# A change to a kernel

A Trainium2 kernel in raw Bass. Each change is traced through the code before it is run; then its result is given, and at the end why.

## The inputs

From the reference program:

~~~python
kernel_name = 'mk_xattn_seq_d2_seqx_r4_8b08bb'
~~~

The reference program's inputs, by name, type and shape:

~~~text
x: float32 [8, 112, 512]
ctx_2048: float32 [8, 375, 512]
mask_BxS2_bf1: bool [8, 375]
L0_xattn_ln1_w: float32 [512]
L0_xattn_ln1_b: float32 [512]
L0_xattn_q_w: float32 [512, 512]
L0_xattn_q_b: float32 [512]
L0_xattn_k_w: float32 [512, 512]
L0_xattn_k_b: float32 [512]
L0_xattn_v_w: float32 [512, 512]
L0_xattn_v_b: float32 [512]
L0_xattn_cproj_w: float32 [512, 512]
L0_xattn_cproj_b: float32 [512]
L0_xattn_ln2_w: float32 [512]
L0_xattn_ln2_b: float32 [512]
L0_xattn_fc_w: float32 [512, 2048]
L0_xattn_fc_b: float32 [2048]
L0_xattn_proj_w: float32 [2048, 512]
L0_xattn_proj_b: float32 [512]
L1_xattn_ln1_scale: float32 [512]
L1_xattn_ln1_offset: float32 [512]
L1_xattn_wq1: float32 [512, 2048]
L1_xattn_bq1: float32 [2048]
L1_xattn_wk1: float32 [512, 2048]
L1_xattn_bk1: float32 [2048]
L1_xattn_wv1: float32 [512, 2048]
L1_xattn_bv1: float32 [2048]
L1_xattn_wo1: float32 [2048, 512]
L1_xattn_bo1: float32 [512]
L1_xattn_bias_k1: float32 [1, 1, 16, 128]
L1_xattn_bias_v1: float32 [1, 1, 16, 128]
L1_xattn_ln2_scale: float32 [512]
L1_xattn_ln2_offset: float32 [512]
L1_xattn_wq2: float32 [512, 2048]
L1_xattn_bq2: float32 [2048]
L1_xattn_wk2: float32 [512, 2048]
L1_xattn_bk2: float32 [2048]
L1_xattn_wv2: float32 [512, 2048]
L1_xattn_bv2: float32 [2048]
L1_xattn_wo2: float32 [2048, 512]
L1_xattn_bo2: float32 [512]
L1_xattn_bias_k2: float32 [1, 1, 16, 128]
L1_xattn_bias_v2: float32 [1, 1, 16, 128]
L1_xattn_ln_mlp_scale: float32 [512]
L1_xattn_ln_mlp_offset: float32 [512]
L1_xattn_w_fc1: float32 [512, 2048]
L1_xattn_b_fc1: float32 [2048]
L1_xattn_w_fc2: float32 [2048, 512]
L1_xattn_b_fc2: float32 [512]
~~~

## The kernel

This version passes the check below. Parts that the changes do not touch are left out, as marked.

~~~python
from contextlib import ExitStack
import concourse.bass as bass
from concourse import mybir
F32 = mybir.dt.float32
F32R = mybir.dt.float32r
U8 = mybir.dt.uint8
ACT = mybir.ActivationFunctionType
ALU = mybir.AluOpType
AX_X = mybir.AxisListType.X
ds = bass.ds
P = 128
NB = 8
LQ = 112
LK = 375
KW = LK + 1
D = 512
DT = D // P
ROWS = NB * LQ
RT = ROWS // P
HALF = ROWS // 2
KEY_TILES = [(0, 128), (128, 128), (256, LK - 256)]
GROUPS = 4
PAIRS = NB // 2
NT = 4
# ... lines 25 to 30 left out
A_L1, B_L1, PER_LAYER = 7, 5, 8
A_M1, B_M1 = A_L1 + 2 * PER_LAYER, B_L1 + 2 * PER_LAYER
N_A, N_B = A_M1 + 4, B_M1 + 4
# ... lines 34 to 40 stand in the diff
    def __init__(self, layer, sub, tile0, unit0, batch0):
# ... lines 42 to 48 stand in the diff
        return self.unit0 + self.sub * (tile - self.tile0)
    def vals(self):
        return [n if i < 2 else n + self.layer for i, (_, n) in enumerate(KEY_TILES)]
class Place:
    def __init__(self, att, a, group, pair, parity, final=False):
        self.att, self.a, self.group, self.pair, self.parity = att, a, group, pair, parity
        self.b = 2 * pair + parity
        self.swap = isinstance(self.b, int) and self.b == NB - 1
        self.final_pair = final
        self.final = final and self.swap
        blocks = a * GROUPS + group
        self.batch = att.batch0 + blocks * NB + self.b
        self.same_parity = att.batch0 // 2 + blocks * PAIRS + pair
# ... lines 62 to 67 stand in the diff
        if self.swap:
            return Place(self.att, self.a, self.group + 1, 0, 0)
        if self.parity:
            return Place(self.att, self.a, self.group, self.pair + 1, 0, self.final_pair)
        return Place(self.att, self.a, self.group, self.pair, 1, self.final_pair)
    def key(self, t):
        if t < NT:
            return self, t
        return None if self.final else (self.next(), t - NT)
# ... lines 77 to 84 left out
    def column(self, kind, t):
        if self.att.layer == 0:
            return kind[0] + t
        return N_CB1 * self.a + kind[1] + NT * self.group + t
ATT0 = Attention(0, SUB0, 0, 0, 0)
ATT1 = Attention(1, 1, NB * NT, NB * NT * SUB0, NB)
def wait(eng, sem, value):
    if isinstance(value, int) and value <= 0:
        return
# ... lines 94 to 100 stand in the diff
            return ctx.enter_context(nc.sbuf_tensor(name, shape, dt))
        def sem(name):
            return ctx.enter_context(nc.semaphore(name))
        ctx_t = sb("ctx_t", [P, DT, NB * KW])
# ... lines 105 to 108 left out
        xk = [sb(f"xk_{s}", [P, 32], F32R) for s in ("hi", "lo")]
        bias_row = sb("bias_row", [P, D])
        mask_u8 = sb("mask_u8", [LQ, NB * LK], U8)
        key_cap = sb("key_cap", [LQ, LK])
        act_t = [sb(f"act_t_{s}", [P, DT, ROWS], F32R) for s in ("hi", "lo")]
        w_raw = [sb(f"w_raw_{s}", [P, DT, D]) for s in "ab"]
        w = [[sb(f"w_{s}_{h}", [P, DT, D], F32R) for h in ("hi", "lo")] for s in "ab"]
        cs = [[sb(f"cs{i}_{h}", [P, DT * CHUNK_MAX], F32R) for h in ("hi", "lo")] for i in range(2)]
        q = [[sb(f"q{i}_{h}", [P, NT * LQ], F32R) for h in ("hi", "lo")] for i in range(2)]
        v = [sb(f"v{i}", [P, 3, D]) for i in range(2)]
# ... lines 119 to 126 stand in the diff
        std = sb("std", [P, RT])
        rstd = sb("rstd", [P, RT])
# ... lines 129 to 135 left out
        ps_t = [bank(f"ps_t{i}") for i in range(2)]
        ps_o = [bank(f"ps_o{i}") for i in range(2)]
        ps_y = [ps_k, ps_v]
        start_in, ctx_in_sem, vecs_in = sem("start_in"), sem("ctx_in"), sem("vecs_in")
        vec_t, vec_ev, vec_split, xv_diff, xv_out = (sem(n) for n in ("vec_t", "vec_ev", "vec_split", "xv_diff", "xv_out"))
# ... lines 141 to 143 left out
        w_lo = [sem(f"w_lo_{s}") for s in "ab"]
        ln_stat, ln_agg, ln_eps, ln_std, ln_rstd, ln_xhat, ln_turn, ln_act, ln_hi, ln_lo = (
            sem("ln_" + n) for n in ("stat", "agg", "eps", "std", "rstd", "xhat", "turn", "act", "hi", "lo"))
        bias_in, bias_add = sem("bias_in"), sem("bias_add")
        q_mm, q_act, q_hi, q_lo = (sem("q_" + n) for n in ("mm", "act", "hi", "lo"))
        q_out = [sem(f"q_out{i}") for i in range(2)]
        q_in = [sem(f"q_in{i}") for i in range(2)]
        cs_hi, cs_lo = sem("cs_hi"), sem("cs_lo")
        k_mm, k_hi, k_lo, k_extra = sem("k_mm"), sem("k_hi"), sem("k_lo"), sem("k_extra")
        v_mm, v_ev = sem("v_mm"), sem("v_ev")
        xv_in = [sem(f"xv_in{i}") for i in range(2)]
        s_mm, s_cap, s_max, s_exp, s_rcp, s_norm = (
# ... lines 156 to 189 stand in the diff
            mlp(1, 2, 4, 15 * RT)
            mlp(1, 3, 4, 16 * RT)
        def batches(eng, att, a, prologue, one_batch):
            def pair(group, p, final=False):
# ... lines 194 to 202 left out
            with eng.Fori(0, GROUPS - 1) as group:
                with eng.Fori(0, PAIRS - 1) as p:
                    pair(group, p)
                pair(group, PAIRS - 1)
# ... lines 207 to 215 stand in the diff
            return col_b if att.layer else col_a
        @block.sync
        def _(sp):
            def load_block(slot, n):
                if not exists(slot, n):
                    return
                wait(sp, w_lo[slot], 4 * n)
                src = (blocks_a, blocks_b)[slot][ds(n, 1)].rearrange("o p f -> (o p) f")
                sp.dma_start(w_raw[slot][:].rearrange("p k n -> p (k n)"), src).then_inc(w_in[slot], 16)
            def ln(e, x0):
                wait(sp, bias_add, RT * e)
                sp.dma_start(bias_row[:], row_bias[ds(e, 1), :].partition_broadcast(P)).then_inc(bias_in, 16)
            def query(layer, a, group, slot, n, step):
                for i in range(2 * NT):
# ... lines 230 to 236 stand in the diff
            def load_q(place):
                wait(sp, s_mm, place.att.units_before(place.tile - NT))
                for s in range(2):
                    src = q_scr[s][ds(place.group, 1), ds(place.b, 1)].rearrange("g b p f -> (g b p) f")
                    sp.dma_start(q[place.parity][s][:].bitcast(F32), src).then_inc(q_in[place.parity], 16)
# ... lines 242 to 245 left out
            def attend(att, a):
# ... lines 247 to 253 left out
                def one_batch(place):
                    after = None if place.final else place.next()
                    if after:
                        load_q(after)
                    if place.swap:
# ... lines 259 to 289 stand in the diff
                if isinstance(fg, int) and m == 1 and fg == 3:
                    for r in range(RT):
                        sp.wait_ge(x_add, x0 + r + 1)
                        sp.dma_start(out[r * P:(r + 1) * P, :], x[:, r, :]).then_inc(stored, 16)
                    sp.wait_ge(stored, 16 * RT)
            sp.dma_start(x[:], x_in.rearrange("(r p) d -> p r d", p=P)).then_inc(start_in, 16)
            sp.dma_start(ident[:], eye).then_inc(vecs_in, 16)
            sp.dma_start(prob[0][0:N_CA, 0:P], vec_a).then_inc(vecs_in, 16)
            sp.dma_start(prob[0][:, P:2 * P], vec_b).then_inc(vecs_in, 16)
            sp.dma_start(prob[0][0:32, 2 * P:3 * P], value_rows).then_inc(vecs_in, 16)
            sp.dma_start(prob[0][0:32, 3 * P:4 * P], value_bias_rows).then_inc(vecs_in, 16)
            sp.dma_start(mask_u8[:], mask_in.partition_broadcast(LQ)).then_inc(vecs_in, 16)
# ... lines 302 to 312 stand in the diff
                pool.wait_ge(bias_in, 16 * e + 16)
# ... lines 314 to 336 stand in the diff
                def one_batch(place):
                    for t in range(NT):
                        tile = place.key(t + att.key_ahead)
                        if att.layer == 1 and tile:
# ... lines 341 to 350 stand in the diff
                if not exists(slot, n):
                    return
                act.wait_ge(w_in[slot], 16 * n + 16)
                for s in subs:
                    if free:
                        act.wait_ge(*free(s))
                    act.activation(w[slot][0][:, :, s * P:(s + 1) * P], w_raw[slot][:, :, s * P:(s + 1) * P],
                                   ACT.Identity).then_inc(w_hi[slot], 1)
            def ln(e, x0):
                act.wait_ge(ln_eps, e + 1)
# ... lines 361 to 373 stand in the diff
                    t, half = i // 2, i % 2
                    col = (N_CB1 * a + C_BQ1 if layer else C_BQ0) + NT * group + t
                    act.wait_ge(q_mm, 8 * step + i + 1)
                    wait(act, q_lo, 8 * step + i - 1)
                    act.sem_inc(act_waited, 1)
# ... lines 379 to 381 left out
            def attend(att, a):
# ... lines 383 to 391 left out
                def value(place, i):
                    n = KEY_TILES[i][1]
                    act.wait_ge(v_mm, 3 * place.batch + i + 1)
                    wait(act, av_mm, att.units_before(place.tile - NT))
                    act.activation(v[place.parity][0:n, i, :], ps_v[0:n, :], ACT.Identity).then_inc(v_ev, 1)
# ... lines 397 to 401 left out
                def exp(place, t, j):
                    unit, buf = place.unit + sub * t + j, (j if layer == 0 else t) % 2
                    act.wait_ge(s_max, unit + 1)
                    wait(act, t_mm, unit - 1)
                    src = ps_s[buf] if layer else prob[buf]
# ... lines 407 to 425 stand in the diff
                    exp(*place.at(0, 0, 1))
                    turned(place, 0, 0)
                def one_batch(place):
                    for t in range(NT):
                        for j in range(sub):
# ... lines 431 to 433 left out
                                exp(*place.at(t, j, 2))
                            if place.swap and j == sub - 1:
# ... lines 436 to 450 stand in the diff
                        u = 12 * (4 * m + fg) + 4 * c + f
                        col = (C_FC0, C_FC1)[m] + 4 * fg + f
                        act.wait_ge(h_mm, u + 1)
                        wait(act, h_lo, u - 1)
                        act.sem_inc(act_waited, 1)
                        act.activation(prob[f % 2][:, 0:nr], ps_s[f % 2][:, 0:nr],
                                       ACT.Gelu if m else ACT.Gelu_apprx_tanh,
# ... lines 458 to 467 stand in the diff
                if not exists(slot, n):
                    return
                for s in subs:
                    dve.wait_ge(w_hi[slot], 4 * n + s + 1)
# ... lines 472 to 484 stand in the diff
                    dve.bn_aggr(mean_var[:, r, :], stats[:, r, :]).then_inc(ln_agg, 1)
# ... lines 486 to 490 left out
                def normalized(r):
                    wait(dve, ln_turn, RT * e + r - 1)
# ... lines 493 to 511 stand in the diff
                    dve.wait_ge(q_hi, 8 * step + i + 1)
                    dve.tensor_tensor(lo, prob[half][:, 0:HALF], hi, ALU.subtract).then_inc(q_lo, 1)
                split_lo(slot, n + 1, range(4))
            def attend(att, a):
                sub, layer = att.sub, att.layer
                def context_hi(place):
                    wait(dve, k_mm, place.tile - NT)
                    dve.tensor_copy(cs[place.parity][0][:, 0:DT * KW].rearrange("p (k n) -> p k n", k=DT),
                                    ctx_t[:, :, ds(place.b * KW, KW)]).then_inc(cs_hi, 1)
# ... lines 521 to 546 left out
                def normalize(place, t, j):
                    unit, buf = place.unit + sub * t + j, (j if layer == 0 else t) % 2
                    dve.wait_ge(s_exp, unit + 1)
                    dve.reciprocal(prob_rcp[0:LQ, buf:buf + 1], prob_sum[0:LQ, buf:buf + 1]).then_inc(s_rcp, 1)
# ... lines 551 to 569 stand in the diff
                    if layer == 0:
# ... lines 571 to 578 left out
                def one_batch(place):
                    for t in range(NT):
                        for j in range(sub):
# ... lines 582 to 589 left out
                            if j == att.key_slot and place.key(t + att.key_ahead):
                                key_lo(*place.key(t + att.key_ahead))
                            if (t, j) == att.context_slot and place.after(2):
# ... lines 593 to 610 stand in the diff
                    wait(dve, y_mm, x0 + MLP_CHUNKS[0][1] // P if c == 2 else x0)
                    for f in range(4):
                        u = 12 * (4 * m + fg) + 4 * c + f
                        hi, lo = (cs[c % 2][s][:, f * CHUNK_MAX:f * CHUNK_MAX + nr] for s in range(2))
                        dve.wait_ge(h_act, u + 1)
                        dve.tensor_copy(hi, prob[f % 2][:, 0:nr]).then_inc(h_hi, 1)
                        dve.wait_ge(h_hi, u + 1)
                        dve.tensor_tensor(lo, prob[f % 2][:, 0:nr], hi, ALU.subtract).then_inc(h_lo, 1)
# ... lines 619 to 625 stand in the diff
                hidden(2)
                split_lo(0, na + 1, range(4))
                add_chunk(1)
                add_chunk(2)
                split_lo(1, nb + 1, range(4))
# ... lines 631 to 642 left out
            extra = [t.rearrange("p (a c) -> p a c", a=2) for t in (xk[0][:], xk[1][:])]
# ... lines 644 to 657 stand in the diff
                (w_h, w_l), (m_h, m_l) = stationary, moving
                pe.matmul(out, w_h, m_h, start=first, stop=False)
                pe.matmul(out, w_h, m_l, start=False, stop=False)
                return pe.matmul(out, w_l, m_h, start=False, stop=last)
            def ln(e, x0):
# ... lines 663 to 670 left out
            def query(layer, a, group, slot, n, step):
                pe.wait_ge(ln_lo, RT * (2 + a if layer else 0) + RT)
                for i in range(2 * NT):
# ... lines 674 to 681 left out
                    last.then_inc(q_mm, 1)
            def attend(att, a):
                sub, layer = att.sub, att.layer
# ... lines 685 to 713 stand in the diff
                        pe.wait_ge(k_lo, place.tile + t + 1)
                        if layer:
                            pe.wait_ge(k_extra, place.tile + t + 1 - att.tile0)
                    if (t, j) == (0, 0):
                        pe.wait_ge(q_in[place.parity], 32 * place.same_parity + 32)
# ... lines 719 to 723 left out
                def turn(place, t, j):
# ... lines 725 to 730 left out
                    last.then_inc(t_mm, 1)
                def weighted(place, t, j):
                    unit, buf = place.unit + sub * t + j, (j if layer == 0 else t) % 2
                    if (t, j) == (0, 0):
# ... lines 735 to 754 stand in the diff
                    for unit in range(1, att.score_ahead):
                        scores(*place.at(0, 0, unit))
                    turn(place, 0, 0)
                def one_batch(place):
                    for t in range(NT):
                        for j in range(sub):
                            if place.at(t, j, 1):
# ... lines 762 to 786 stand in the diff
                    for f in range(4):
                        u = 12 * (4 * m + fg) + 4 * c + f
                        pe.wait_ge(w_lo[0], 4 * na + f + 1)
                        wait(pe, h_act, u - 1)
# ... lines 791 to 813 left out
            pe.wait_ge(vecs_in, 16 * 6)
# ... lines 815 to 821 stand in the diff
    from concourse.bass_utils import run_bass_kernel_spmd
    g = {name: np.asarray(value) for name, value in inputs.items()}
    l0, l1 = (lambda n: g["L0_xattn_" + n]), (lambda n: g["L1_xattn_" + n])
    def blocks(weight):
        rows, columns = weight.shape
# ... lines 827 to 866 left out
~~~

## The check

Each version is built for the chip and then run in the instruction-level simulator with its race detector on. The run must end, and the outputs must be finite and agree with the reference within bounds. A version can fail by a data race, a semaphore race, a deadlock, NaN or inf, wrong values, a read of memory that it has not written, or a refusal by the build. The simulator fills memory that was never written with NaN and refuses most reads of bytes that still belong to an earlier tile.

## Change 1, to the kernel above

~~~diff
--- before.py
+++ after.py
@@ -34,7 +34,9 @@
 C_BQ0, C_BK0, C_BV0, C_FC0, C_FC1, C_LN = 0, 4, 8, 12, 28, 44
 N_CA = C_LN + 8 * 5
 C_BQ1, C_BK1, C_BV1, C_XK1, N_CB1 = 0, 16, 32, 48, 64
-OUT_CHUNKS = [(0, 4), (4, 3)]
+OUT_CHUNKS = [(0, 3), (3, 3), (6, 2)]
+CHUNK_FREE = [-(-(b0 + nb) * LQ // P) for b0, nb in OUT_CHUNKS]
+CHUNK_OF = [min(c for c, (b0, nb) in enumerate(OUT_CHUNKS) if (r + 1) * P <= (b0 + nb) * LQ) for r in range(RT)]
 MLP_CHUNKS = [(0, 384), (384, 256), (640, 256)]
 CHUNK_MAX = 384
 class Attention:
@@ -42,7 +44,11 @@
         self.layer, self.sub = layer, sub
         self.tile0, self.unit0, self.batch0 = tile0, unit0, batch0
         self.score_ahead = 3 if layer == 0 else 2
-        self.key_ahead, self.key_slot = (2, 2) if layer == 0 else (3, 0)
+        self.key_ahead = 2 if layer == 0 else 3
+        self.key_parts = {2: (0, 2), 3: (2, DT)} if layer == 0 else {0: (0, DT)}
+        self.key_slot = max(self.key_parts)
+        self.value_parts = {(t, j): (t - 1, *part) for t in range(1, NT)
+                            for j, part in ({0: (0, 2), 1: (2, DT)} if layer == 0 else {0: (0, DT)}).items()}
         self.context_slot = (2, 0) if layer == 0 else (1, 0)
         self.keys = LK if layer == 0 else KW
     def units_before(self, tile):
@@ -62,6 +68,7 @@
         self.block = blocks
         self.tile = self.batch * NT
         self.unit = att.units_before(self.tile)
+        self.stores = blocks * PAIRS + pair
         self.block_a = A_K0 if att.layer == 0 else A_L1 + 2 + PER_LAYER * a + group
         self.block_b = B_V0 if att.layer == 0 else B_L1 + 2 + PER_LAYER * a + group
     def next(self):
@@ -94,7 +101,7 @@
     eng.wait_ge(sem, value)
 def build(nc, x_in, ctx_in, mask_in, blocks_a, blocks_b, vec_a, vec_b, value_rows, value_bias_rows, row_bias, eye, out):
     q_scr = [nc.dram_tensor(f"q_{s}_scratch", [GROUPS, NB, P, NT * LQ], F32).ap() for s in ("hi", "lo")]
-    o_scr = [nc.dram_tensor(f"o_{s}_scratch", [GROUPS, NT, P, ROWS], F32).ap() for s in ("hi", "lo")]
+    o_scr = nc.dram_tensor("o_scratch", [GROUPS, NB, P, NT * LQ], F32).ap()
     xv_scr = nc.dram_tensor("extra_value_scratch", [2, GROUPS, D], F32).ap()
     with ExitStack() as ctx:
         def sb(name, shape, dt=F32):
@@ -119,8 +126,7 @@
         k = [[sb(f"k{i}_{h}", [P, KW], F32R) for h in ("hi", "lo")] for i in range(2)]
         prob = [sb(f"prob{i}", [P, D]) for i in range(2)]
         prob_t = [sb(f"prob_t{i}", [P, 3 * LQ]) for i in range(2)]
-        o = sb("o", [P, D])
-        o_split = [sb(f"o_{h}", [P, NT * LQ], F32R) for h in ("hi", "lo")]
+        o = [sb(f"o{i}", [P, D]) for i in range(2)]
         stats = sb("stats", [P, RT, 6])
         mean_var = sb("mean_var", [P, RT, 2])
         var_eps = sb("var_eps", [P, RT])
@@ -156,34 +162,38 @@
             sem("s_" + n) for n in ("mm", "cap", "max", "exp", "rcp", "norm"))
         cap_half, cap_full = sem("cap_half"), sem("cap_full")
         t_mm, t_ev, av_mm = sem("t_mm"), sem("t_ev"), sem("av_mm")
-        o_ev, o_hi, o_lo, o_out = sem("o_ev"), sem("o_hi"), sem("o_lo"), sem("o_out")
-        o_in = [sem(f"o_in{i}") for i in range(2)]
+        o_ev, o_hi, o_lo = sem("o_ev"), sem("o_hi"), sem("o_lo")
+        o_out = [sem(f"o_out{i}") for i in range(2)]
+        first_in, first_hi, first_lo = (sem("first_" + n) for n in ("in", "hi", "lo"))
+        p_in = [sem(f"p_in{i}") for i in range(len(OUT_CHUNKS))]
+        p_hi, p_lo = sem("p_hi"), sem("p_lo")
         y_mm, x_add = sem("y_mm"), sem("x_add")
         h_mm, h_act, h_hi, h_lo = (sem("h_" + n) for n in ("mm", "act", "hi", "lo"))
         stored = sem("stored")
         act_waited, dve_waited, pool_waited, sp_waited = (sem(n + "_waited") for n in ("act", "dve", "pool", "sp"))
         block = ctx.enter_context(nc.Block())
-        def schedule(eng, ln, query, attend, project, mlp, projected=None):
+        def schedule(eng, ln, contexts, query, attend, project, mlp):
             ln(0, 0)
+            contexts(ATT0, 0)
             query(0, 0, 0, 0, A_Q0, 0)
             attend(ATT0, 0)
             project(0, 0, 0, 0, A_O0, 0, 0)
             ln(1, RT)
             mlp(0, 0, 1, RT)
-            with eng.Fori(1, 4) as fg:
+            with eng.Fori(1, 3) as fg:
                 mlp(0, fg, 1, RT * (fg + 1))
+            mlp(0, 3, 1, RT * 4, True)
             with eng.Fori(0, 2) as a:
                 ln(2 + a, 5 * RT + 4 * RT * a)
+                contexts(ATT1, a)
                 with eng.Fori(0, GROUPS // 2) as half:
                     for slot, first in ((0, A_L1), (1, B_L1)):
                         query(1, a, 2 * half + slot, slot, PER_LAYER * a + half + first, 1 + 4 * a + 2 * half + slot)
                 attend(ATT1, a)
-                with eng.Fori(0, GROUPS // 2) as half:
-                    for slot, first in ((0, A_L1 + 6), (1, B_L1 + 6)):
-                        project(1, a, 2 * half + slot, slot, PER_LAYER * a + half + first,
-                                1 + 4 * a + 2 * half + slot, 5 * RT + 4 * RT * a + 2 * RT * half + RT * slot)
-                if projected:
-                    projected(a)
+                for group in range(GROUPS):
+                    slot = group % 2
+                    project(1, a, group, slot, PER_LAYER * a + group // 2 + (B_L1 if slot else A_L1) + 6,
+                            1 + 4 * a + group, 5 * RT + 4 * RT * a + RT * group)
             ln(4, 13 * RT)
             with eng.Fori(0, 2) as fg:
                 mlp(1, fg, 4, 13 * RT + RT * fg)
@@ -207,9 +217,18 @@
             with eng.Fori(0, PAIRS - 1) as p:
                 pair(GROUPS - 1, p)
             pair(GROUPS - 1, PAIRS - 1, final=True)
-        V_SLOTS = [{(1, 1): 0, (2, 1): 1, (3, 1): 2}, {(1, 0): 0, (2, 0): 1, (3, 0): 2}]
+        def value_ends(att, t, j):
+            i, _, end = att.value_parts.get((t, j), (None, 0, 0))
+            return i if end == DT else None
         def mlp_block(m, fg):
             return (A_M0, A_M1)[m] + fg, (B_M0, B_M1)[m] + fg
+        def landing(c):
+            return cs[c // 2][c % 2][:, 0:OUT_CHUNKS[c][1] * NT * LQ].bitcast(F32)
+        def split_place(part, c):
+            b0, nb = OUT_CHUNKS[c]
+            return act_t[part][:, :, b0 * LQ:(b0 + nb) * LQ].rearrange("p t (b r) -> p b t r", b=nb)
+        def skip(*_):
+            return
         def exists(slot, n):
             return not isinstance(n, int) or n < (N_A, N_B)[slot]
         def cols(att):
@@ -230,7 +249,7 @@
                     t, half = i // 2, i % 2
                     sp.wait_ge(q_lo, 8 * step + i + 1)
                     for s in range(2):
-                        src = cs[half][s][:, 0:HALF].bitcast(F32).rearrange("p (b r) -> p b r", b=NB // 2)
+                        src = q[half][s][:].bitcast(F32).rearrange("p (b r) -> p b r", b=NB // 2)
                         dst = q_scr[s][ds(group, 1), half * 4:half * 4 + 4, :, t * LQ:(t + 1) * LQ]
                         sp.dma_start(dst.rearrange("o b p r -> p (o b) r"), src).then_inc(q_out[half], 16)
                 load_block(slot, n + 2)
@@ -259,31 +278,33 @@
                         if after:
                             load_extra_value(after, 0)
                         load_block(0, place.block_a + 2)
-                        if after or att.layer == 0:
-                            load_block(1, place.block_b + 2)
-                    sp.wait_ge(o_lo, place.batch + 1)
-                    for s in range(2):
-                        dst = o_scr[s][ds(place.group, 1), :, :, ds(place.b * LQ, LQ)].rearrange("g h p r -> p (g h) r")
-                        sp.dma_start(dst, o_split[s][:].bitcast(F32).rearrange("p (h r) -> p h r", h=NT)).then_inc(o_out, 16)
+                        load_block(1, place.block_b + 2)
+                    if att.layer == 0:
+                        return
+                    if place.final_pair and place.parity == 0:
+                        for i in range(2):
+                            sp.wait_ge(o_out[i], 16 * place.stores)
+                        for t in range(NT):
+                            src = o_scr[0, :, :, t * LQ:(t + 1) * LQ].rearrange("b p r -> p b r")
+                            dst = act_t[1][:, t, :].bitcast(F32).rearrange("p (b r) -> p b r", b=NB)
+                            sp.dma_start(dst, src).then_inc(first_in, 16)
+                    sp.wait_ge(o_ev, NT * place.batch + NT)
+                    dst = o_scr[ds(place.group, 1), ds(place.b, 1)].rearrange("g b p f -> (g b p) f")
+                    sp.dma_start(dst, o[place.parity][:, 0:NT * LQ]).then_inc(o_out[place.parity], 16)
                     if place.swap and after:
                         load_extra_value(after, 1)
                 batches(sp, att, a, prologue, one_batch)
             def project(layer, a, group, slot, n, step, x0):
-                for c, (r0, nr) in enumerate(OUT_CHUNKS):
-                    wait(sp, y_mm, x0 - RT + r0 + nr)
-                    sp.sem_inc(sp_waited, 1)
-                    sp.wait_ge(o_out, 32 * NB * (1 + 4 * (a + 1) if layer else 1))
-                    sp.sem_inc(sp_waited, 1)
-                    for s in range(2):
-                        src = o_scr[s][ds(group, 1), :, :, r0 * P:(r0 + nr) * P].rearrange("g h p r -> p (g h) r")
-                        sp.dma_start(act_t[s][:, :, r0 * P:(r0 + nr) * P].bitcast(F32), src).then_inc(o_in[c], 16)
-                    if c == 0 and layer:
-                        load_block(1 - slot, n - B_L1 + A_L1 + 2 if slot else n - A_L1 + B_L1 + 1)
-                if layer == 0:
-                    load_block(slot, n + 2)
-            def projected(a):
-                load_block(1, B_L1 + 9 + PER_LAYER * a)
-            def mlp(m, fg, e, x0):
+                if layer and group + 1 < GROUPS:
+                    for i in range(2):
+                        sp.wait_ge(o_out[i], 16 * PAIRS * GROUPS * (a + 1))
+                    for c, (b0, nb) in enumerate(OUT_CHUNKS):
+                        if group:
+                            sp.wait_ge(p_lo, 3 * (3 * a + group - 1) + c + 1)
+                        src = o_scr[group + 1, b0:b0 + nb].rearrange("b p f -> p b f")
+                        sp.dma_start(landing(c).rearrange("p (b f) -> p b f", b=nb), src).then_inc(p_in[c], 16)
+                load_block(slot, n + 2)
+            def mlp(m, fg, e, x0, last=False):
                 na, nb = mlp_block(m, fg)
                 load_block(0, na + 2)
                 load_block(1, nb + 2)
@@ -302,11 +323,11 @@
             load_block(0, 0)
             load_block(1, 0)
             sp.dma_start(ctx_t[:].rearrange("p k n -> p (k n)"), ctx_in).then_inc(ctx_in_sem, 16)
+            sp.wait_ge(xv_diff, 1)
+            sp.dma_start(xv_scr.rearrange("a g (t n) -> (a g t) n", n=P), key_cap[0:32, 0:P]).then_inc(xv_out, 16)
             load_block(0, 1)
             load_block(1, 1)
-            sp.wait_ge(xv_diff, 1)
-            sp.dma_start(xv_scr.rearrange("a g (t n) -> (a g t) n", n=P), key_cap[0:32, 0:P]).then_inc(xv_out, 16)
-            schedule(sp, ln, query, attend, project, mlp, projected)
+            schedule(sp, ln, skip, query, attend, project, mlp)
         @block.gpsimd
         def _(pool):
             def ln(e, x0):
@@ -314,23 +335,38 @@
                 for r in range(RT):
                     pool.wait_ge(ln_xhat, RT * e + r + 1)
                     pool.tensor_tensor(x[:, r, :], x[:, r, :], bias_row[:], ALU.add).then_inc(bias_add, 1)
+            def context_lo(place):
+                pool.wait_ge(cs_hi, place.batch + 1)
+                pool.tensor_tensor(cs[place.parity][1][:, 0:DT * KW].rearrange("p (k n) -> p k n", k=DT),
+                                   ctx_t[:, :, ds(place.b * KW, KW)],
+                                   cs[place.parity][0][:, 0:DT * KW].rearrange("p (k n) -> p k n", k=DT),
+                                   ALU.subtract).then_inc(cs_lo, 1)
+            def contexts(att, a):
+                if att.layer == 0:
+                    pool.wait_ge(ctx_in_sem, 16)
+                else:
+                    pool.wait_ge(y_mm, 5 * RT + 4 * RT * a)
+                    pool.sem_inc(pool_waited, 1)
+                for place in (Place(att, a, 0, 0, 0), Place(att, a, 0, 0, 1)):
+                    pool.tensor_copy(cs[place.parity][0][:, 0:DT * KW].rearrange("p (k n) -> p k n", k=DT),
+                                     ctx_t[:, :, ds(place.b * KW, KW)]).then_inc(cs_hi, 1)
+                    context_lo(place)
             def attend(att, a):
-                def context_lo(place):
-                    pool.wait_ge(cs_hi, place.batch + 1)
-                    pool.tensor_tensor(cs[place.parity][1][:, 0:DT * KW].rearrange("p (k n) -> p k n", k=DT),
-                                       ctx_t[:, :, ds(place.b * KW, KW)],
-                                       cs[place.parity][0][:, 0:DT * KW].rearrange("p (k n) -> p k n", k=DT),
-                                       ALU.subtract).then_inc(cs_lo, 1)
                 def extra_key(place, t):
                     col = 16 * place.a + NT * place.group + t
                     wait(pool, s_mm, att.units_before(place.tile + t - 1))
                     pool.sem_inc(pool_waited, 1)
                     pool.tensor_copy(k[t % 2][0][:, LK:KW], xk[0][:, ds(col, 1)])
                     pool.tensor_copy(k[t % 2][1][:, LK:KW], xk[1][:, ds(col, 1)]).then_inc(k_extra, 1)
+                def output(place):
+                    rows = ds(place.b * LQ, LQ)
+                    z = o[place.parity][:, 0:NT * LQ].rearrange("p (t r) -> p t r", t=NT)
+                    pool.wait_ge(o_ev, NT * place.batch + NT)
+                    pool.sem_inc(pool_waited, 1)
+                    pool.tensor_copy(act_t[0][:, :, rows], z).then_inc(o_hi, 1)
+                    pool.wait_ge(o_hi, place.batch + 1)
+                    pool.tensor_tensor(act_t[1][:, :, rows], z, act_t[0][:, :, rows], ALU.subtract).then_inc(o_lo, 1)
                 def prologue(place):
-                    pool.wait_ge(ctx_in_sem, 16)
-                    context_lo(place)
-                    context_lo(place.next())
                     if att.layer == 1:
                         for t in range(att.key_ahead):
                             extra_key(place, t)
@@ -341,10 +377,11 @@
                             extra_key(*tile)
                         if t == att.context_slot[0] and place.after(2):
                             context_lo(place.after(2))
+                    if att.layer == 0:
+                        output(place)
                 batches(pool, att, a, prologue, one_batch)
-            skip = lambda *_: None
             pool.wait_ge(vec_split, 2)
-            schedule(pool, ln, skip, attend, skip, skip)
+            schedule(pool, ln, contexts, skip, attend, skip, skip)
         @block.scalar
         def _(act):
             def split_hi(slot, n, subs, free):
@@ -361,13 +398,16 @@
                 act.activation(std[:], var_eps[:], ACT.Sqrt).then_inc(ln_std, 1)
                 for r in range(RT):
                     act.wait_ge(ln_turn, RT * e + r + 1)
-                    wait(act, ln_lo, RT * e + r)
+                    wait(act, ln_lo, RT * e + r - 1)
                     act.sem_inc(act_waited, 1)
                     for c in range(DT):
-                        last = act.activation(o[:, c * P:(c + 1) * P], ps_t[r % 2][:, c * P:(c + 1) * P], ACT.Identity,
+                        last = act.activation(o[r % 2][:, c * P:(c + 1) * P], ps_t[r % 2][:, c * P:(c + 1) * P], ACT.Identity,
                                               bias=col_a[:, ds(C_LN + 8 * e + 4 + c, 1)],
                                               scale=col_a[:, ds(C_LN + 8 * e + c, 1)])
                     last.then_inc(ln_act, 1)
+                if isinstance(e, int) and e == 0:
+                    split_hi(0, 0, range(4), None)
+                    split_hi(1, 0, range(4), None)
             def query(layer, a, group, slot, n, step):
                 scale = float((HD1 if layer else HD0) ** -0.5)
                 for i in range(2 * NT):
@@ -407,19 +447,30 @@
                     act.activation(prob[buf][0:LQ, 0:att.keys], src[0:LQ, 0:att.keys], ACT.Exp,
                                    bias=max_neg[0:LQ, buf:buf + 1],
                                    accum_out=prob_sum[0:LQ, buf:buf + 1]).then_inc(s_exp, 1)
-                def output(place):
-                    act.wait_ge(av_mm, att.units_before(place.tile + NT))
-                    wait(act, o_lo, place.batch)
+                def output(place, t):
+                    act.wait_ge(av_mm, att.units_before(place.tile + t + 1))
+                    if t == 0:
+                        if layer == 0:
+                            wait(act, o_lo, place.batch - 1)
+                        else:
+                            wait(act, o_out[place.parity], 16 * place.stores)
                     act.sem_inc(act_waited, 1)
-                    for t in range(NT):
-                        act.activation(o[:, t * LQ:(t + 1) * LQ], ps_o[place.parity][:, t * LQ:(t + 1) * LQ],
-                                       ACT.Identity, bias=cols(att)[:, ds(place.column((C_BV0, C_BV1), t), 1)])\
-                            .then_inc(o_ev, 1)
+                    act.activation(o[place.parity][:, t * LQ:(t + 1) * LQ], ps_o[t % 2][:, 0:LQ],
+                                   ACT.Identity, bias=cols(att)[:, ds(place.column((C_BV0, C_BV1), t), 1)])\
+                        .then_inc(o_ev, 1)
+                def first_outputs(t):
+                    if t == 0:
+                        act.wait_ge(first_in, 16 * NT * (a + 1))
+                    act.activation(act_t[0][:, t, :], act_t[1][:, t, :].bitcast(F32), ACT.Identity).then_inc(first_hi, 1)
                 def prologue(place):
-                    for i in range(3):
-                        value(place, i)
+                    if layer == 0:
+                        for i in range(3):
+                            value(place, i)
                     key_hi(place, 0)
                     key_hi(place, 1)
+                    if layer == 1:
+                        for i in range(3):
+                            value(place, i)
                     exp(place, 0, 0)
                     if layer == 1:
                         key_hi(place, 2)
@@ -436,15 +487,24 @@
                                 split_hi(0, place.block_a + 1, [t], lambda s: (k_mm, place.tile + s + 1))
                             if j == att.key_slot and place.key(t + att.key_ahead):
                                 key_hi(*place.key(t + att.key_ahead))
-                            if (t, j) in V_SLOTS[layer] and not place.final:
-                                value(place.next(), V_SLOTS[layer][t, j])
+                            if j == sub - 1:
+                                output(place, t)
+                            if value_ends(att, t, j) is not None and not place.final:
+                                value(place.next(), value_ends(att, t, j))
                             if place.swap and (t, j) == (0, 0):
                                 split_hi(1, place.block_b + 1, range(4), lambda s: (v_mm, 3 * place.batch + 3))
-                    output(place)
+                            if layer == 1 and place.final:
+                                first_outputs(t)
                 batches(act, att, a, prologue, one_batch)
             def project(layer, a, group, slot, n, step, x0):
+                if layer and group + 1 < GROUPS:
+                    for c in range(len(OUT_CHUNKS)):
+                        act.wait_ge(p_in[c], 16 * (3 * a + group + 1))
+                        act.wait_ge(y_mm, x0 + CHUNK_FREE[c])
+                        act.activation(split_place(0, c), landing(c).rearrange("p (b t r) -> p b t r", t=NT, r=LQ),
+                                       ACT.Identity).then_inc(p_hi, 1)
                 split_hi(slot, n + 1, range(4), lambda s: (y_mm, x0 + RT))
-            def mlp(m, fg, e, x0):
+            def mlp(m, fg, e, x0, last=False):
                 na, nb = mlp_block(m, fg)
                 for c, (r0, nr) in enumerate(MLP_CHUNKS):
                     for f in range(4):
@@ -458,10 +518,8 @@
                                        bias=col_a[:, ds(col, 1)]).then_inc(h_act, 1)
                 split_hi(0, na + 1, range(4), lambda s: (h_mm, 12 * (4 * m + fg) + 8 + s + 1))
                 split_hi(1, nb + 1, range(4), lambda s: (y_mm, x0 + RT))
-            split_hi(0, 0, range(4), None)
-            split_hi(1, 0, range(4), None)
             act.wait_ge(vec_ev, 4)
-            schedule(act, ln, query, attend, project, mlp)
+            schedule(act, ln, skip, query, attend, project, mlp)
         @block.vector
         def _(dve):
             def split_lo(slot, n, subs):
@@ -472,13 +530,13 @@
                     part = slice(s * P, (s + 1) * P)
                     dve.tensor_tensor(w[slot][1][:, :, part], w_raw[slot][:, :, part], w[slot][0][:, :, part],
                                       ALU.subtract).then_inc(w_lo[slot], 1)
+            def statistics(r):
+                dve.bn_stats(stats[:, r, :], x[:, r, :]).then_inc(ln_stat, 1)
             def ln(e, x0):
-                for r in range(RT):
-                    if isinstance(e, int) and e == 0:
-                        dve.wait_ge(start_in, 16)
-                    else:
-                        dve.wait_ge(x_add, x0 - RT + r + 1)
-                    dve.bn_stats(stats[:, r, :], x[:, r, :]).then_inc(ln_stat, 1)
+                if isinstance(e, int) and e == 0:
+                    dve.wait_ge(start_in, 16)
+                    for r in range(RT):
+                        statistics(r)
                 dve.wait_ge(ln_stat, RT * e + RT)
                 dve.sem_inc(dve_waited, 1)
                 for r in range(RT):
@@ -493,19 +551,23 @@
                     dve.tensor_scalar(prob[r % 2][:], x[:, r, :], mean_var[:, r, 0:1], rstd[:, r:r + 1],
                                       ALU.subtract, ALU.mult).then_inc(ln_xhat, 1)
                 normalized(0)
+                normalized(1)
                 for r in range(RT):
-                    if r + 1 < RT:
-                        normalized(r + 1)
-                    z = o[:].rearrange("p (k n) -> p k n", k=DT)
+                    z = o[r % 2][:].rearrange("p (k n) -> p k n", k=DT)
                     dve.wait_ge(ln_act, RT * e + r + 1)
                     dve.tensor_copy(act_t[0][:, :, r * P:(r + 1) * P], z).then_inc(ln_hi, 1)
+                    if r + 2 < RT:
+                        normalized(r + 2)
                     dve.wait_ge(ln_hi, RT * e + r + 1)
                     dve.tensor_tensor(act_t[1][:, :, r * P:(r + 1) * P], z, act_t[0][:, :, r * P:(r + 1) * P],
                                       ALU.subtract).then_inc(ln_lo, 1)
+                if isinstance(e, int) and e == 0:
+                    split_lo(0, 0, range(4))
+                    split_lo(1, 0, range(4))
             def query(layer, a, group, slot, n, step):
                 for i in range(2 * NT):
                     t, half = i // 2, i % 2
-                    hi, lo = (cs[half][s][:, 0:HALF] for s in range(2))
+                    hi, lo = (q[half][s][:] for s in range(2))
                     dve.wait_ge(q_act, 8 * step + i + 1)
                     wait(dve, q_out[half], 32 * (4 * step + t))
                     dve.tensor_copy(hi, prob[half][:, 0:HALF]).then_inc(q_hi, 1)
@@ -551,19 +613,11 @@
                     dve.wait_ge(s_rcp, unit + 1)
                     dve.tensor_scalar(prob[buf][0:LQ, 0:att.keys], prob[buf][0:LQ, 0:att.keys],
                                       prob_rcp[0:LQ, buf:buf + 1], None, ALU.mult).then_inc(s_norm, 1)
-                def output(place):
-                    dve.wait_ge(o_ev, NT * place.batch + NT)
-                    wait(dve, o_out, 32 * place.batch)
-                    dve.tensor_copy(o_split[0][:], o[:, 0:NT * LQ]).then_inc(o_hi, 1)
-                    dve.wait_ge(o_hi, place.batch + 1)
-                    dve.tensor_tensor(o_split[1][:], o[:, 0:NT * LQ], o_split[0][:], ALU.subtract).then_inc(o_lo, 1)
+                def first_outputs(t):
+                    dve.wait_ge(first_hi, NT * a + t + 1)
+                    dve.tensor_tensor(act_t[1][:, t, :], act_t[1][:, t, :].bitcast(F32), act_t[0][:, t, :],
+                                      ALU.subtract).then_inc(first_lo, 1)
                 def prologue(place):
-                    if layer == 0:
-                        dve.wait_ge(ctx_in_sem, 16)
-                    for half in range(2):
-                        dve.wait_ge(q_out[half], 32 * NT * (1 + 4 * (a + 1) if layer else 1))
-                    context_hi(place)
-                    context_hi(place.next())
                     key_lo(place, 0)
                     key_lo(place, 1)
                     maximum(place, 0, 0)
@@ -593,18 +647,28 @@
                                 context_hi(place.after(2))
                             if place.swap and (t, j) == (0, 0):
                                 split_lo(1, place.block_b + 1, range(4))
-                    output(place)
+                            if layer == 1 and place.final:
+                                first_outputs(t)
                 batches(dve, att, a, prologue, one_batch)
-            def add_y(r, e, x0):
+            def add_y(r, e, x0, last):
                 dve.wait_ge(y_mm, x0 + r + 1)
                 dve.wait_ge(bias_add, RT * e + r + 1)
                 wait(dve, x_add, x0 + r + 1 - RT)
                 dve.tensor_tensor(x[:, r, :], ps_y[r % 2][:], x[:, r, :], ALU.add).then_inc(x_add, 1)
+                if last:
+                    dve.wait_ge(x_add, x0 + r + 1)
+                    statistics(r)
             def project(layer, a, group, slot, n, step, x0):
+                more = layer and group + 1 < GROUPS
                 for r in range(RT):
-                    add_y(r, 2 + a if layer else 0, x0)
+                    add_y(r, 2 + a if layer else 0, x0, not more)
+                    if more and r + 1 in CHUNK_FREE:
+                        c = CHUNK_FREE.index(r + 1)
+                        dve.wait_ge(p_hi, 3 * (3 * a + group) + c + 1)
+                        dve.tensor_tensor(split_place(1, c), landing(c).rearrange("p (b t r) -> p b t r", t=NT, r=LQ),
+                                          split_place(0, c), ALU.subtract).then_inc(p_lo, 1)
                 split_lo(slot, n + 1, range(4))
-            def mlp(m, fg, e, x0):
+            def mlp(m, fg, e, x0, last=False):
                 na, nb = mlp_block(m, fg)
                 def hidden(c):
                     r0, nr = MLP_CHUNKS[c]
@@ -619,7 +683,7 @@
                 def add_chunk(c):
                     r0, nr = MLP_CHUNKS[c]
                     for r in range(r0 // P, (r0 + nr) // P):
-                        add_y(r, e, x0)
+                        add_y(r, e, x0, last)
                 hidden(0)
                 hidden(1)
                 add_chunk(0)
@@ -644,14 +708,11 @@
             dve.tensor_copy(extra[0], by_layer[0][:, :, C_XK1:N_CB1]).then_inc(vec_split, 1)
             dve.wait_ge(vec_split, 1)
             dve.tensor_tensor(extra[1], by_layer[0][:, :, C_XK1:N_CB1], extra[0], ALU.subtract).then_inc(vec_split, 1)
-            dve.wait_ge(vecs_in, 16 * 6)
             dve.tensor_tensor(key_cap[0:32, 0:P], prob[0][0:32, 2 * P:3 * P], prob[0][0:32, 3 * P:4 * P],
                               ALU.subtract).then_inc(xv_diff, 1)
-            split_lo(0, 0, range(4))
-            split_lo(1, 0, range(4))
             dve.wait_ge(xv_out, 16)
             dve.wait_ge(xv_diff, 1)
-            schedule(dve, ln, query, attend, project, mlp)
+            schedule(dve, ln, skip, query, attend, project, mlp)
         @block.tensor
         def _(pe):
             def product(out, stationary, moving, first, last):
@@ -685,29 +746,33 @@
                 def context_ready(place):
                     pe.wait_ge(cs_hi, place.batch + 1)
                     pe.wait_ge(cs_lo, place.batch + 1)
-                def key(place, t):
+                def key(place, t, part=(0, DT)):
                     tile = place.tile + t
-                    if t == 0:
-                        context_ready(place)
-                    pe.wait_ge(w_lo[0], 4 * place.block_a + t + 1)
-                    wait(pe, k_lo, tile)
-                    for c in range(DT):
+                    if part[0] == 0:
+                        if t == 0:
+                            context_ready(place)
+                        pe.wait_ge(w_lo[0], 4 * place.block_a + t + 1)
+                        wait(pe, k_lo, tile)
+                    for c in range(*part):
                         last = product(ps_k[:, 0:KW],
                                        [w[0][s][:, c, t * P:(t + 1) * P] for s in range(2)],
                                        [cs[place.parity][s][:, c * KW:(c + 1) * KW] for s in range(2)],
                                        c == 0, c == DT - 1)
-                    last.then_inc(k_mm, 1)
-                def value(place, i):
-                    if i == 0:
-                        context_ready(place)
-                        pe.wait_ge(w_lo[1], 4 * place.block_b + 4)
-                    wait(pe, v_ev, 3 * place.batch + i)
+                    if part[1] == DT:
+                        last.then_inc(k_mm, 1)
+                def value(place, i, start=0, end=DT):
+                    if start == 0:
+                        if i == 0:
+                            context_ready(place)
+                            pe.wait_ge(w_lo[1], 4 * place.block_b + 4)
+                        wait(pe, v_ev, 3 * place.batch + i)
                     k0, n = KEY_TILES[i]
-                    for c in range(DT):
+                    for c in range(start, end):
                         last = product(ps_v[0:n, :],
                                        [cs[place.parity][s][:, c * KW + k0:c * KW + k0 + n] for s in range(2)],
                                        [w[1][s][:, c, :] for s in range(2)], c == 0, c == DT - 1)
-                    last.then_inc(v_mm, 1)
+                    if end == DT:
+                        last.then_inc(v_mm, 1)
                 def scores(place, t, j):
                     unit, buf = place.unit + sub * t + j, (j if layer == 0 else t) % 2
                     if j == 0:
@@ -735,20 +800,25 @@
                         pe.wait_ge(v_ev, 3 * place.batch + 3)
                         if layer:
                             pe.wait_ge(xv_in[place.parity], 16 * place.block + 16)
-                        wait(pe, o_ev, NT * (place.batch - 1))
+                    if j == 0:
+                        wait(pe, o_ev, NT * place.batch + t - 1)
                     pe.wait_ge(t_ev, unit + 1)
                     rows = slice(0, P) if layer else slice(HD0 * j, HD0 * (j + 1))
                     for i, n in enumerate(att.vals()):
-                        last = pe.matmul(ps_o[place.parity][rows, t * LQ:(t + 1) * LQ],
+                        last = pe.matmul(ps_o[t % 2][rows, 0:LQ],
                                          v[place.parity][0:n, i, t * P + rows.start:t * P + rows.stop],
                                          prob_t[buf][0:n, i * LQ:(i + 1) * LQ], start=(i == 0), stop=(i == 2))
                     last.then_inc(av_mm, 1)
                 def prologue(place):
                     pe.wait_ge(q_act, 8 * (1 + 4 * (a + 1) if layer else 1))
-                    for i in range(3):
-                        value(place, i)
+                    if layer == 0:
+                        for i in range(3):
+                            value(place, i)
                     key(place, 0)
                     key(place, 1)
+                    if layer == 1:
+                        for i in range(3):
+                            value(place, i)
                     scores(place, 0, 0)
                     if layer == 1:
                         key(place, 2)
@@ -762,25 +832,29 @@
                                 turn(*place.at(t, j, 1))
                             if place.at(t, j, att.score_ahead):
                                 scores(*place.at(t, j, att.score_ahead))
-                            if j == att.key_slot and place.key(t + att.key_ahead):
-                                key(*place.key(t + att.key_ahead))
+                            if j in att.key_parts and place.key(t + att.key_ahead):
+                                key(*place.key(t + att.key_ahead), att.key_parts[j])
                             weighted(place, t, j)
-                            if (t, j) in V_SLOTS[layer] and not place.final:
-                                value(place.next(), V_SLOTS[layer][t, j])
+                            if (t, j) in att.value_parts and not place.final:
+                                value(place.next(), *att.value_parts[t, j])
                 batches(pe, att, a, prologue, one_batch)
             def bank_read(r, x0):
                 wait(pe, x_add, x0 + r - 1 if r else x0)
             def project(layer, a, group, slot, n, step, x0):
                 pe.wait_ge(w_lo[slot], 4 * n + 4)
-                for c, (r0, nr) in enumerate(OUT_CHUNKS):
-                    pe.wait_ge(o_in[c], 32 * step + 32)
-                    for r in range(r0, r0 + nr):
-                        bank_read(r, x0)
-                        for t in range(NT):
-                            last = product(ps_y[r % 2][:], [act_t[s][:, t, r * P:(r + 1) * P] for s in range(2)],
-                                           [w[slot][s][:, t, :] for s in range(2)], t == 0, t == NT - 1)
-                        last.then_inc(y_mm, 1)
-            def mlp(m, fg, e, x0):
+                if layer == 0:
+                    pe.wait_ge(o_lo, NB)
+                elif group == 0:
+                    pe.wait_ge(first_lo, NT * (a + 1))
+                for r in range(RT):
+                    if layer and group:
+                        pe.wait_ge(p_lo, 3 * (3 * a + group - 1) + CHUNK_OF[r] + 1)
+                    bank_read(r, x0)
+                    for t in range(NT):
+                        last = product(ps_y[r % 2][:], [act_t[s][:, t, r * P:(r + 1) * P] for s in range(2)],
+                                       [w[slot][s][:, t, :] for s in range(2)], t == 0, t == NT - 1)
+                    last.then_inc(y_mm, 1)
+            def mlp(m, fg, e, x0, last=False):
                 na, nb = mlp_block(m, fg)
                 def up(c):
                     r0, nr = MLP_CHUNKS[c]
@@ -815,7 +889,7 @@
             pe.wait_ge(cleared, 1)
             pe.transpose(ps_t[0][:, 0:N_CA], prob[0][0:N_CA, 0:P], ident[0:N_CA, 0:N_CA])
             pe.transpose(ps_t[1][:, 0:P], prob[0][:, P:2 * P], ident[:]).then_inc(vec_t, 1)
-            schedule(pe, ln, query, attend, project, mlp)
+            schedule(pe, ln, skip, query, attend, project, mlp)
 def kernel(**inputs):
     import numpy as np
     import concourse.bacc as bacc
~~~

### Trace

1. Hunks in order.
 - Constants: OUT_CHUNKS becomes batches (0,3),(3,3),(6,2); CHUNK_FREE and CHUNK_OF are new.
 - Attention: key and value products split into parts; Place gains `stores`.
 - `o_scr` is one fp32 scratch; `o` is two buffers and `o_split` goes.
 - Semaphores: `o_out` per parity, `first_*`, `p_*`.
 - Schedule: `contexts` added; layer-1 projects unrolled; mlp(0,3) peeled.
 - SP: query stores from `q`, output stores, chunk loads into `cs`, and the `xv_scr` store moves before load_block(.,1).
 - Pool: first contexts, layer-0 output split.
 - ACT: ln uses o[r%2]; per-tile output from ps_o[t%2]; first_outputs; project split.
 - DVE: statistics moved, query split into `q`, project lo split.
 - PE: split key/value, ps_o by t, project waits.

2. Chunk numbers. Batch ends are 336, 672, 896 rows; CHUNK_FREE = ceil(336/128)=3, ceil(672/128)=6, 7. CHUNK_OF: r=0,1 end at 128, 256 → 0; r=2 ends at 384 → 1; r=3,4 end at 512, 640 → 1; r=5 ends at 768 → 2; r=6 → 2. Overwriting chunk 0 (rows 0..335) needs r=0..2 finished: y_mm x0+3. Chunk 1 needs 6, chunk 2 needs 7. Right.

3. Landing sizes. c=0 takes cs[0][0], c=1 cs[0][1], c=2 cs[1][0]. Width 3*4*112 = 1344; CHUNK_MAX=384, so a cs row is 4*384=1536. It fits. HALF=448 and NT*LQ=448, so q as query staging fits too.

4. Is `q` safe as query staging while load_q writes it? SP's load_q comes in attend. The left-out prologue (lines 247 to 253) loads q for the first place, and would need q_out for the same DRAM read anyway; q_out completion covers the staging read. For the next query (layer 1) DVE overwrites q[half] hi. Last readers are PE scores of the earlier attend. DVE waits q_act, which follows q_mm, which PE issues after the scores in order and after later matmuls. PE completes in order per the Trainium skill's TensorE page. Closed. The q_in writes finished before the scores read them.

5. Does the wait q_out in DVE's query still bound reuse? `wait(dve, q_out[half], 32*(4*step+t))`: two DMAs of 16 per t, four t per step. Good. Two parity semaphores with several DMAs in flight wait for totals. Good.

6. Context first writes. Layer 0: Pool copies cs[0], cs[1] after ctx_in. Nothing else uses cs before. PE waits cs_hi and cs_lo. Batches 0 and 1 increment cs_hi to 2; DVE's context_hi for batch 2 follows. Are Pool's and DVE's increments of cs_hi ordered? DVE's batch-2 copy waits k_mm for batch 0 done, which required cs_hi ≥1 and cs_lo ≥1. At slot (2,0) in batch 0, `wait(dve, k_mm, place.tile - NT)` with place.tile=8 means k_mm≥4. Could Pool's batch-1 copy be late? PE waits cs_hi ≥2 for batch-1 key tile 0, k_mm 5. DVE before (2,0): in layer 0 key_ahead=2, key_slot=3, so key(0+2), key(1+2) are batch-0 tiles 2, 3; batch 1 tile 0 comes at t=2, j=3, after (2,0). Value of batch 1: value_parts (1,0):(0,0,2), so PE's value(batch 1, 0, start=0) at t=1, j=0 calls context_ready, waiting cs_hi≥2 and cs_lo≥2. DVE at (2,0) has performed key_lo for t=1, j=3, tile 3, whose PE key part at t=1, j=3 follows value at (1,0) in PE order. So k_mm ≥4 implies PE passed cs_hi ≥2. DVE waits for 4 exactly. Closed for layer 0.

7. Layer 1: context_slot (1,0), key_ahead 3, key parts {0: (0,4)}, value_parts (1,0),(2,0),(3,0). DVE at (1,0) of batch 0 runs context_hi(place.after(2)), waiting k_mm ≥ tile(batch 0)+4. Tile 3 key of batch 0 is issued by PE at t=0, j=0; value of batch 1 first at (1,0) on PE, after weighted. Key of batch 1 tile 0 is at t=1, j=0. So PE has not yet waited cs_hi for batch 1 when k_mm reaches tile+4. Could Pool's copy of batch 1 still be unfinished? Pool's copies precede in order: copy 0, context_lo 0, copy 1, context_lo 1, then extra_key. scores(place,0,0) in layer 1 wait `k_extra, place.tile + t + 1 - att.tile0`, raised by Pool in attend's prologue after both contexts. Pool's extra_key is a Pool instruction after context_lo(1), which itself waited `cs_hi ≥ batch+1` on the sequencer; that wait completes before extra_key issues. DVE at (1,0) has done maximum of earlier units, so s_mm, so k_extra ≥1, so cs_hi from batch 1 landed. Closed. Also the semaphore cannot be met by different increments.

8. What of cs in layer 1 for `contexts`: Pool waits y_mm ≥ 5*RT+4*RT*a. Writes cs[0][hi] and lo. Earlier users: mlp hidden chunks in cs, read by PE down products; y_mm at mlp end 5*RT covers them. For a=1: landing reads. cs was read by ACT (p_hi) and DVE (p_lo) up to group 2's project; group 3's products wait p_lo for all chunks, and y_mm=9*RT follows. Closed. DVE's hi hidden writes precede. For mlp(1,...) after a=1, DVE's hidden writes cs: it performed the last p_lo itself, and group-3 products need p_lo 18. PE's key readings are earlier. Closed.

9. Landing loads in project group 0 on SP: cs overwritten by DMA after o_out totals. `16*PAIRS*GROUPS*(a+1)`: stores per parity per a =16, so 256(a+1). The last of these stores follows o_ev of the last place, which follows av_mm on PE after every key and value. So cs is free. In group 1 SP waits p_lo 3*(3a)+c+1, the DVE read; ACT's read precedes through p_hi. p_in: each group one 16: 16*(3a+group+1). Good.

10. first_in path. At final_pair, parity 0: SP waits o_out ≥16*stores; for a=0, pair 15, stores = (blocks)*4+3 = 15. Group 0 stores are complete. Destination act_t[1] : free? Its readers are the queries, finished at q_act total in PE's prologue. Four DMAs: 16*NT*(a+1). ACT waits at t=0 of final. DVE reads via first_hi, in place, elementwise. act_t[0] too. Closed.

11. o_scr WAR: a=1 group 0 store against landing and first reads of a=0; p_in reads completed well before, through p_lo. act output waits `o_out[parity], 16*stores`: per parity previous store count equals stores. For layer 0 with blocks spanning, o_scr is unused; layer-1 stores start at 0 with a=0. ACT o[0] reuse from layer-0 and ln: ln_act then DVE's ln_lo precedes query. Closed. Inside ln, ACT's `ln_lo ≥ RT*e + r - 1` matches two buffers.

12. ln DVE order: normalized(r+2) waits ln_turn ≥ r+1, already implied by ln_act r+1. No cycle. Pool adds bias after ln_xhat. Statistics for e=1 come in project(0): last=True, RT increments; mlp last at fg=3 for e=2; layer-1 a gives group 3. For ln_stat, e=2 needs 3*RT; peeled mlp supplies. ln(4) gets 5*RT. Good. stats overwritten while bn_aggr of the earlier ln is done: ln_eps chain precedes.

13. ps_o by t: weighted waits o_ev ≥ NT*batch+t-1, j==0. ACT's output(t) at j==sub-1 waits av_mm for t, in order. Could it deadlock? PE at (t,j) issues weighted before value; in layer 1 ACT output(t) comes before value(next). PE turn(at 1) needs s_norm of the next unit, whose exp ACT issued earlier. ACT's output(t) waits PE weighted(t,sub-1), which needs t_ev, issued by ACT earlier: `turned` of unit+1 lies in left-out lines, ahead. ACT key_hi at key_slot precedes output; PE key precedes weighted. Consistent. Layer 0 `o_lo ≥ batch-1` waits on Pool, whose output waits o_ev and Pool's own o_hi.

14. Layer-0 Pool output writes act_t[0] for batch 0 at its rows while query's products are long finished: PE's prologue waits q_act 8. DVE's query reads prob, not act_t. Closed. The project wait o_lo ≥ NB covers all. Pool context_lo at context_slot then waits only cs_hi, before output; no cycle.

15. Startup: SP now waits xv_diff before load_block(0,1), and ln(0) SP follows. DVE's xv_diff lost its `vecs_in` 96 wait. PE waits `vecs_in` 96 before `vec_t`; the copy of `extra` needs columns produced from it. The deciding `vec_t` wait on DVE is in left-out lines 631 to 642. SP's block-1 loads wait w_lo 4, now raised at the end of DVE's ln(0), while SP's bias load sits behind them. Does ln(0) on DVE need the bias? In the printed lines only Pool waits bias_in, and add_y waits bias_add much later. No cycle.

16. Weight stream, layer 1. Attend loads slot B up to B_L1+7+8a; projects use B_L1+6 and +7, load +8 and +9. The w_lo waits match splits at project ends, so the removal of `projected` and the cross-slot load leaves no missing or doubled block.

17. Split PSUM groups. Layer 0: value parts at j=0,1 in ps_v, key parts at j=2,3 in ps_k; different banks, one open group each. The start waits v_ev and k_lo sit on the first part. Key reaches j=3, and ACT's and DVE's key_slot is also 3; scores of tile t+2 start at (t+1,1), later. Space falls: 3584 bytes of o_split leave, 2048 enter.

18. Weighing. Nothing printed fails. The riskiest new access is the q staging in step 4: load_q of the second place overwrites q[1], read by the half-1 stores, and SP's q_out wait lies in left-out lines 247 to 253; the same prologue must await both halves for batches 4 to 7 in DRAM. The cs reuse closes by `y_mm` and `p_lo`. The forecast is a pass, with some doubt left for the unseen waits.

Verdict before the run: it passes the check (chance of passing: 77 in 100).

### Result

The version passed the check.

## Why change 1 passed

A near version failed with a data race:

~~~text
PsumBankConflict: PSUM bank conflict (core 0): Activation READ(ps_o0) and the earlier PE WRITE(ps_o0) both use PSUM bank 6, partitions 0-31, and nothing orders them: the earlier instruction is PE instruction #255 and engine Activation is only synchronized with PE instructions through #249.
Prior Instruction I-8929 :  PE Matmult out=[dt.float32@ps_o0_set+112:[[512, 32], [1, 112]]] in=[dt.float32@prob_t0_set+224:[[336, 119], [1, 112]], dt.float32@v0_set+1152:[[1536, 119], [1, 32]]] start_tensor_calc=False stop_tensor_calc=True tile_size=(128, 32) tile_position=(0, 0)  update:S[av_mm]++1
[cut]
~~~

From that version to this one:

~~~diff
--- before.py
+++ after.py
@@ -456,5 +456,5 @@
                             wait(act, o_out[place.parity], 16 * place.stores)
                     act.sem_inc(act_waited, 1)
-                    act.activation(o[place.parity][:, t * LQ:(t + 1) * LQ], ps_o[place.parity][:, t * LQ:(t + 1) * LQ],
+                    act.activation(o[place.parity][:, t * LQ:(t + 1) * LQ], ps_o[t % 2][:, 0:LQ],
                                    ACT.Identity, bias=cols(att)[:, ds(place.column((C_BV0, C_BV1), t), 1)])\
                         .then_inc(o_ev, 1)
@@ -488,13 +488,12 @@
                             if j == att.key_slot and place.key(t + att.key_ahead):
                                 key_hi(*place.key(t + att.key_ahead))
+                            if j == sub - 1:
+                                output(place, t)
                             if value_ends(att, t, j) is not None and not place.final:
                                 value(place.next(), value_ends(att, t, j))
-                            if t and j == 0:
-                                output(place, t - 1)
                             if place.swap and (t, j) == (0, 0):
                                 split_hi(1, place.block_b + 1, range(4), lambda s: (v_mm, 3 * place.batch + 3))
                             if layer == 1 and place.final:
                                 first_outputs(t)
-                    output(place, NT - 1)
                 batches(act, att, a, prologue, one_batch)
             def project(layer, a, group, slot, n, step, x0):
@@ -802,9 +801,10 @@
                         if layer:
                             pe.wait_ge(xv_in[place.parity], 16 * place.block + 16)
-                        wait(pe, o_ev, NT * (place.batch - 1))
+                    if j == 0:
+                        wait(pe, o_ev, NT * place.batch + t - 1)
                     pe.wait_ge(t_ev, unit + 1)
                     rows = slice(0, P) if layer else slice(HD0 * j, HD0 * (j + 1))
                     for i, n in enumerate(att.vals()):
-                        last = pe.matmul(ps_o[place.parity][rows, t * LQ:(t + 1) * LQ],
+                        last = pe.matmul(ps_o[t % 2][rows, 0:LQ],
                                          v[place.parity][0:n, i, t * P + rows.start:t * P + rows.stop],
                                          prob_t[buf][0:n, i * LQ:(i + 1) * LQ], start=(i == 0), stop=(i == 2))
~~~

The easiest place to break was the per-tile output. ACT copies tile `t` out of PSUM as soon as `av_mm` covers it, while PE goes on to the next tile. Here PE writes `ps_o[t % 2][rows, 0:LQ]` and ACT reads `ps_o[t % 2][:, 0:LQ]`, so adjacent tiles use different banks. Reuse of a bank is held by `wait(pe, o_ev, NT * place.batch + t - 1)`: before tile 2 of batch 0 it demands 1, the read of tile 0. Before tile 0 of batch 1 it demands 3, the read of tile 2.

The near version used `ps_o[place.parity]` with columns `t * LQ:(t + 1) * LQ`. Its message names a PE write at `ps_o0_set+112`, `v0_set+1152`, partitions 0-31. 1152 is 2*512+128, so this is i=2, t=1, j=0, in layer 0. The ACT read is likely `output(place, 0)`, ordered by `av_mm` only behind tile 0. Columns are disjoint, but the bank and partitions are shared. The rule comes from the message, and the Trainium skill's PSUM page agrees: two engines in one bank and quadrant collide even at disjoint columns.

On a chip. No chip run of this version is shown, and a pass in the simulator leaves that open.

The trace in hindsight. The forecast was right. Step 13 comes nearest: it quotes the `o_ev` wait and ACT's `av_mm` wait, but tests them for deadlock and never asks whether PE and ACT share a bank, so the central risk was only half closed. Step 7's "so k_extra ≥1" is the deciding count for a=0 only; at a=1 the wait is 160-32+1 = 129, and the argument still holds. Step 8's "Writes cs[0][hi] and lo" falls short: Pool's `contexts` writes `cs[0]` and `cs[1]`. Steps 4 and 18 rested on the left-out prologue, and steps 13 and 15 partly on left-out lines. The pass settles, for the simulator, the doubts about q staging and the startup order.

To carry over. When an evacuation moves from once per batch to once per tile, check that the tile being read and the tile being written lie in different PSUM banks, and that the writer waits for the read two tiles back; disjoint columns of one bank do not help.
